# A change to a kernel

A Trainium2 kernel in raw Bass. Each change is traced through the code before it is run; then its result is given, and at the end why.

## The inputs

From the reference program:

~~~python
kernel_name = 'mk_vit_tower_cls_d1_tok_img768_r4_4bf7af'
~~~

The reference program's inputs, by name, type and shape:

~~~text
x: float32 [4, 3, 64, 64]
cls_tok: float32 [1, 1, 192]
L0_tok_W0: float32 [64, 48]
L0_tok_b0: float32 [64]
L0_tok_W1: float32 [64, 192]
L0_tok_b1: float32 [64]
L0_tok_W2: float32 [64, 768]
L0_tok_b2: float32 [64]
L0_tok_Wf: float32 [192, 192]
L0_tok_bf: float32 [192]
L0_tok_idx0: int32 [4096]
L0_tok_idx1: int32 [1024]
L0_tok_idx2: int32 [256]
L0_attn_w_qkv: float32 [192, 576]
L0_attn_w_proj: float32 [192, 192]
L0_attn_b_proj: float32 [192]
L0_ffn_router_w: float32 [192, 8]
L0_ffn_router_b: float32 [8]
L0_ffn_w1: float32 [8, 192, 512]
L0_ffn_w2: float32 [8, 192, 512]
L0_ffn_w3: float32 [8, 512, 192]
~~~

## The kernel

This version passes the check below. Parts that the changes do not touch are left out, as marked.

~~~python
from contextlib import ExitStack
import concourse.bass as bass
from concourse import mybir
ALU = mybir.AluOpType
ACT = mybir.ActivationFunctionType
AX_X = mybir.AxisListType.X
F32 = mybir.dt.float32
BF16 = mybir.dt.bfloat16
I32 = mybir.dt.int32
U32 = mybir.dt.uint32
B = 4
GRID = 64
CH = 3
GP = 16
N = GRID * GRID // GP
S = N + 1
C = 192
KH = C // 2
EMB = 64
H = 8
D = C // H
HG = 4
G = H // HG
HP = 32
GH = HG * D
P = 128
HALVES = N // P
TILES = B * HALVES + 1
CLS = TILES - 1
E = 8
HID = 512
HC = HID // P
ROW = C + 4
REG = (B * S + P - 1) // P * P
SLOTS = (B * S + E * (P - 1)) // P
STEPS = 4
assert (SLOTS - 3) % STEPS == 0
PAD_ROW = E * REG
NO_ROW = 1 << 20
EPS = 1e-5
SCALE = float(D) ** -0.5
G1 = 2
G2 = 8
N1, N2 = N // 4, N // 16
V0, V1, V2 = CH, CH * 4, CH * 16
L0, L1, L2 = GP * V0, GP * V1, GP * V2
GATHERS = GP // G2 + GP // G1 + HALVES * GP
COL1 = GP // G2
COL0 = COL1 + GP // G1
K_ID = 0
K_I1 = K_ID + P
K_MQ = K_I1 + 2 * HALVES * P
K_M8 = K_MQ + HG
K_SEL = K_M8 + G * H
K_E = K_SEL + G * P
K_BASE = K_E + E
K_TRI = K_BASE + E
K_ONE = K_TRI + P
K_J = K_ONE + P
NJ = REG // P
K_LE = K_J + E * NJ
K_S = K_LE + E * E
K_S128 = K_S + SLOTS * E
K_END = K_S128 + SLOTS
def build(nc, pix0, pix1, pix2, idx, lw, wft, lb, bf, cls_tok, wqkv, wproj, bproj, rw, rb, w1, w2, w3,
          consts, interp2, out):
    with ExitStack() as ctx:
        def sb(name, shape, dt=F32):
            return ctx.enter_context(nc.sbuf_tensor(name, shape, dt))
        area = sb("area", [P, 2 * H * HALVES * S])
        def carve(at, *shape):
            n = 1
            for size in shape[1:]:
                n *= size
            names = " ".join("abcd"[:len(shape) - 1])
            sizes = dict(zip("abcd", shape[1:]))
            return area[0:shape[0], at:at + n].rearrange(f"p ({names}) -> p {names}", **sizes), at + n
        def sem(name):
            return ctx.enter_context(nc.semaphore(name))
        scratch = nc.dram_tensor("routed_rows", (PAD_ROW + P, ROW), F32, kind="Internal").ap()
        psum = ctx.enter_context(nc.psum_tensor("psum", [P, 8, 512], F32))
        bank = [psum[:, i, :] for i in range(8)]
        k = sb("k", [P, K_END])
        ident = k[:, K_ID:K_ID + P]
        idx_sb = sb("idx_sb", [P, GATHERS], I32)
        lw_sb, at = carve(0, EMB, L0 + L1 + L2)
        wft_sb, at = carve(at, EMB, 3, C)
# ... lines 88 to 138 left out
        rpt = sb("rpt", [P, 2, S])
        part = sb("part", [P, S])
        ot = sb("ot", [P, B, G, S])
        rpc = sb("rpc", [P, 2, G, 2])
        rows = sb("rows", [P, TILES, ROW])
        h1 = rows[:, :, 0:C]
        rows_i = rows[:, :, :].bitcast(I32)
        stat2 = sb("stat2", [P, 2, 6])
        vare = sb("vare", [P, TILES])
        xn2 = sb("xn2", [P, 2, C])
        xt2 = sb("xt2", [KH, 2, 2, P])
        logits = sb("logits", [P, 2, E])
        top = sb("top", [P, 2, E])
        topi = sb("topi", [P, 2, E], U32)
        ntop = sb("ntop", [P, 2])
        prob_e = sb("prob_e", [P, 2, E])
        prob_s = sb("prob_s", [P, 2])
        chosen = sb("chosen", [P, TILES, E], BF16)
        place = sb("place", [P, 2, E])
        place2 = sb("place2", [P, 2, E])
        pos = sb("pos", [P, TILES])
        pos_i = sb("pos_i", [P, TILES], I32)
        empty = sb("empty", [P, 1, ROW])
        slot_f = sb("slot_f", [1, 2, SLOTS])
        slot_g = sb("slot_g", [1, SLOTS])
        slot_i = sb("slot_i", [1, 2, SLOTS], I32)
        xs, at = carve(0, P, SLOTS * ROW)
        xs_i = xs[:, :].bitcast(I32)
        xn3, at = carve(at, P, C)
        xt3, at = carve(at, KH, 2, P)
        gate, at = carve(at, P, HID)
        hid, at = carve(at, P, HID)
        hid_t, at = carve(at, P, HC, P)
        o_bf = sb("o_bf", [P, C], BF16)
        y, at = carve(at, P, C)
        y_row = sb("y_row", [P, 1], U32)
        nt, at = carve(at, 1, E * NJ + 6 * E)
        upto, at = carve(at, 1, E * E + E)
        le, at = carve(at, 1, SLOTS * E)
        wle, at = carve(at, 1, SLOTS * E)
        idx_in, lw_in, wft_in, k_in, int2_in, small_in, wqkv_in, attn_w_in, rout_w_in = (
            sem(n) for n in ("idx_in", "lw_in", "wft_in", "k_in", "int2_in", "small_in", "wqkv_in", "attn_w_in",
                             "rout_w_in"))
        w_in = [sem(f"w{e}_in") for e in range(E)]
        px2_in, px1_in = sem("px2_in"), sem("px1_in")
        px0_in = [sem(f"px0_in{i}") for i in range(HALVES)]
        px2_by_image, px1_by_image, px0_by_image = sem("px2_by_image"), sem("px1_by_image"), sem("px0_by_image")
        prep = sem("prep")
        consts_bf, lb_ready = sem("consts_bf"), sem("lb_ready")
        cw_mm, cw_ev = sem("cw_mm"), sem("cw_ev")
        clsn, cls_t, cls_ev, vcls_mm, vcls_ev = (sem(n) for n in ("clsn", "cls_t", "cls_ev", "vcls_mm", "vcls_ev"))
# ... lines 190 to 205 left out
        lg_mm, lg_ready, ntop_ready, pexp_ready, prob_ready, chosen_ready, rank_mm, place_ready, pos_ready = (
            sem(n) for n in ("lg_mm", "lg_ready", "ntop_ready", "pexp_ready", "prob_ready", "chosen_ready", "rank_mm",
                             "place_ready", "pos_ready"))
        row_ids, empty_ready, empty_out, row_out, cnt_mm, slots_ready = (
            sem(n) for n in ("row_ids", "empty_ready", "empty_out", "row_out", "cnt_mm", "slots_ready"))
        xs_in, xn3_ready, xt3_t, xt3_ev, up_mm, gate_ready, hid_ready, hid_t_t, hid_t_ev, down_mm, obf_ready, y_ready = (
            sem(n) for n in ("xs_in", "xn3_ready", "xt3_t", "xt3_ev", "up_mm", "gate_ready", "hid_ready", "hid_t_t",
                             "hid_t_ev", "down_mm", "obf_ready", "y_ready"))
        y_out, dve_done, h1_ready = (sem(n) for n in ("y_out", "dve_done", "h1_ready"))
        block = ctx.enter_context(nc.Block())
        MISC = (6, 7)
        HEADS = B * H
        PLAN = []
        for b in range(B):
            prev, nxt = b > 0, b + 1 < B
            PLAN += [
                [("ct", b)] + [("rk", b - 2)] * (b > 1),
                [("f", G * b - 1)] * prev + [("q", G * (b + 1))] * nxt,
                [("k", G * (b + 1))] * nxt,
                [("pj", b - 1)] * prev,
                [("q", G * (b + 1) + 1)] * nxt,
                [("f", G * b)] + [("k", G * (b + 1) + 1)] * nxt,
                [("cs", b + 1)] * nxt + [("xr", b - 1)] * prev,
                [("lg", b - 1)] * prev,
            ]
        PLAN += [[("rk", B - 2)], [("f", G * B - 1)], [],
                 [(kind, b) for kind in ("pj", "xr", "lg", "rk") for b in (B - 1, B)] + [("cn", 0)]]
        TURN_LAG = 2
        VALUES_LAG = 6
        FIRST = [(kind, g) for g in range(G) for kind in ("q", "k")] + [("cs", 0)]
        SPARE = {task: bank[MISC[i % 2]] for i, task in enumerate(FIRST + sum(PLAN, []))}
        def after_slots(eng, signal, s, each=1):
            if not (isinstance(s, int) and s == 0):
                eng.wait_ge(signal, s * each)
        @block.sync
        def _(sp):
            sp.dma_start(idx_sb[:, :], idx).then_inc(idx_in, 16)
            sp.dma_start(lw_sb[:, :], lw).then_inc(lw_in, 16)
            sp.dma_start(wft_sb[:, :, :], wft).then_inc(wft_in, 16)
            sp.dma_start(tok_l[L0:P, :, :, :].rearrange("p b h n -> p (b h n)"), interp2).then_inc(int2_in, 16)
            sp.dma_start(wqkv_sb[:, :, :], wqkv.rearrange("(p t) n -> p t n", t=2)).then_inc(wqkv_in, 16)
            sp.dma_start(wproj_sb[:, :, :], wproj).then_inc(attn_w_in, 16)
            sp.dma_start(rw_sb[:, :, :], rw.rearrange("(p t) n -> p t n", t=2)).then_inc(rout_w_in, 16)
            sp.dma_start(rb_sb[:, :], rb.broadcast_to([P, E])).then_inc(rout_w_in, 16)
            sp.wait_ge(empty_ready, 1)
            sp.wait_ge(px0_in[1], 16 * GP)
            for e in range(E):
                sp.dma_start(scratch[e * REG:(e + 1) * REG, :].rearrange("(p t) c -> p t c", p=P),
                             empty[:, :, :].broadcast_to([P, REG // P, ROW])).then_inc(empty_out, 16)
            sp.dma_start(scratch[PAD_ROW:PAD_ROW + P, :], empty[:, 0, :]).then_inc(empty_out, 16)
            for e in range(E):
                for i, w in enumerate((w1, w2)):
                    at = (2 * e + i) * 2 * HID
                    sp.dma_start(w12_sb[:, at:at + 2 * HID],
                                 w[e].rearrange("(p t) n -> p (t n)", t=2)).then_inc(w_in[e], 16)
                sp.dma_start(w3_sb[:, e * HC * C:(e + 1) * HC * C],
                             w3[e].rearrange("(p t) n -> p (t n)", t=HC)).then_inc(w_in[e], 16)
            sp.wait_ge(slots_ready, 1)
            sp.wait_ge(row_out, 16 * TILES)
            def load_slot(s):
                first = sp.value_load(slot_i[0:1, 1, bass.ds(s, 1)], min_val=0, max_val=PAD_ROW)
                after_slots(sp, xs_in, s, 16)
                sp.dma_start(xs[:, bass.ds(s * ROW, ROW)], scratch[bass.ds(first, P), :]).then_inc(xs_in, 16)
            load_slot(0)
            with sp.Fori(1, SLOTS) as s:
                load_slot(s)
        def tiles(b):
            return (HALVES * b, HALVES, P) if b < B else (CLS, 1, B)
        @block.gpsimd
        def _(pool):
            def gather(dst, src, col, signal):
                pool.indirect_dma_start(
                    out=dst, out_offset=None, in_=src,
                    in_offset=bass.IndirectOffsetOnAxis(ap=idx_sb[:, col:col + 1].bitcast(U32), axis=0),
                ).then_inc(signal, 16)
            def inverse_deviation(dst, var, n, signal):
                pool.tensor_tensor(dst, var, half_neg[:, 0:n][0:dst.shape[0]], ALU.pow).then_inc(signal, 1)
            pool.wait_ge(idx_in, 16)
            for g in range(GP // G2):
                gather(px2[:, g, :], pix2, g, px2_in)
            for g in range(GP // G1):
                gather(px1[:, g, :], pix1, COL1 + g, px1_in)
            pool.wait_ge(prep, 2)
            pool.wait_ge(var1_ready, 1)
            inverse_deviation(rstd1[0:B, CLS:TILES], mv1[0:B, CLS, 1:2], 1, rstd1_ready)
            for g in range(GP):
                gather(px0[:, g, :], pix0, COL0 + g, px0_in[0])
            for g in range(GP):
                if g == 13:
                    pool.wait_ge(var1_ready, 2)
                    inverse_deviation(rstd1[:, 0:B], mv1[:, 0:B, 1], B, rstd1_ready)
                gather(px0[:, GP + g, :], pix0, COL0 + GP + g, px0_in[1])
            pool.iota(rows_i[:, 0:CLS, C + 3], [[S, B], [P, HALVES]], base=1,
                      channel_multiplier=1).then_inc(row_ids, 1)
            pool.iota(rows_i[0:B, CLS, C + 3:C + 4], [[0, 1]], base=0, channel_multiplier=S).then_inc(row_ids, 1)
            pool.wait_ge(var1_ready, 3)
            inverse_deviation(rstd1[:, B:2 * B], mv1[:, B:2 * B, 1], B, rstd1_ready)
            def scatter(t, n):
                pool.indirect_dma_start(
                    out=scratch, out_offset=bass.IndirectOffsetOnAxis(ap=pos_i[0:n, t:t + 1].bitcast(U32), axis=0),
                    in_=rows[0:n, t, :], in_offset=None).then_inc(row_out, 16)
            def row_deviations(b):
                pool.wait_ge(var2_ready, b + 1)
                t, n, m = tiles(b)
                inverse_deviation(rows[0:m, t:t + n, C + 1], vare[0:m, t:t + n], n, rstd2_ready)
            def send_rows(b):
                t, n, m = tiles(b)
                pool.wait_ge(pos_ready, b + 1)
                pool.wait_ge(rstd2_ready, b + 1)
                pool.wait_ge(row_ids, 2)
                if b == 0:
                    pool.wait_ge(empty_out, 16 * (E + 1))
                for i in range(n):
                    scatter(t + i, m)
            def spread_queries(n):
                b, g = divmod(n, G)
                pool.wait_ge(q_in, n + 1)
                if b >= 2:
                    pool.wait_ge(sc_mm, H * (b - 1))
                for h in range(HG):
                    pool.tensor_scalar(q_head[:, b % 2, g, h, :], q_sb[:, 0:N], k[0:GH, K_MQ + h:K_MQ + h + 1], None,
                                       ALU.mult).then_inc(q_ev, 1)
            work = {"q": spread_queries, "pj": row_deviations, "rk": send_rows}
            for kind, n in FIRST + sum(PLAN, []):
                if kind in work:
                    work[kind](n)
            for s in range(SLOTS):
                pool.wait_ge(y_ready, s + 1)
                pool.indirect_dma_start(out=out, out_offset=bass.IndirectOffsetOnAxis(ap=y_row[:, 0:1], axis=0),
                                        in_=y[:, :], in_offset=None, bounds_check=B * S - 1,
                                        oob_is_err=False).then_inc(y_out, 16)
            pool.wait_ge(y_out, 16 * SLOTS)
        def probs_in(eng, hh):
            eng.wait_ge(pt_dve, (hh + 2) // 2)
            if hh >= 1:
                eng.wait_ge(pt_act, (hh + 1) // 2)
        @block.tensor
        def _(pe):
            def mm(dst, lhs, rhs, first, last):
                return pe.matmul(dst, lhs, rhs, start=first, stop=last)
            pe.wait_ge(lw_in, 16)
            pe.wait_ge(wft_in, 16)
            rounds = [[(0, L0, 0)], [(L0 + (L1 // G1) * g, L1 // G1, 1) for g in range(G1)]]
            rounds += [[(L0 + L1 + (L2 // G2) * g, L2 // G2, 2) for g in (j, j + 1)] for j in range(0, G2, 2)]
            for r, work in enumerate(rounds):
                if r >= 2:
                    pe.wait_ge(cw_ev, r - 1)
                for i, (at, m, level) in enumerate(work):
                    last = mm(bank[MISC[r % 2]][0:m, i * C:(i + 1) * C], lw_sb[:, at:at + m], wft_sb[:, level, :],
                              True, True)
                last.then_inc(cw_mm, 1)
            pe.wait_ge(k_in, 16)
            pe.wait_ge(clsn, 1)
            for t in range(2):
                last = pe.transpose(bank[5][0:KH, t * B:(t + 1) * B], xn1c[:, t:C:2], ident[0:B, 0:B])
            last.then_inc(cls_t, 1)
            pe.wait_ge(cls_ev, 1)
# ... lines 363 to 433 left out
            def queries_or_keys(kind, n, dst):
                b, g = divmod(n, G)
                at = (0 if kind == "q" else C) + g * GH
                for t in range(2):
                    last = mm(dst[0:GH, 0:S], wqkv_sb[:, t, at:at + GH], xt1[:, t, b, :], t == 0, t == 1)
                last.then_inc(q_mm if kind == "q" else k_mm, 1)
            def class_scores(b, dst):
                pe.wait_ge(qc_ev, G * (b + 1))
                pe.wait_ge(k_ev, G * (b + 1))
                for g in range(G):
                    last = mm(dst[0:H, 0:S], q_cls[:, b % 2, g, :], k_sb[:, b % 2, g, :], g == 0, g == G - 1)
                last.then_inc(csc_mm, 1)
            def class_turn(b, dst):
                pe.wait_ge(crp_ready, b + 1)
                for i in range(HALVES):
                    pe.transpose(dst[:, i * H:(i + 1) * H], probs_c[:, i * P:(i + 1) * P], ident[0:H, 0:H])
                for g in range(G):
                    last = mm(dst[:, 32 + 2 * g:34 + 2 * g], k[0:H, K_SEL + g * P:K_SEL + (g + 1) * P], rp_c[:, :],
                              True, True)
                last.then_inc(cp_t, 1)
            def scores(hh):
                b, h = divmod(hh, H)
                pe.wait_ge(q_ev, hh + 1)
                if h % HG == 0:
                    pe.wait_ge(k_ev, hh // HG + 1)
                if hh >= 2:
                    pe.wait_ge(exp_ready, 2 * (hh - 1))
                for i in range(HALVES):
                    last = mm(bank[2 * (hh % 2) + i][:, 0:S], q_head[:, b % 2, h // HG, h % HG, i * P:(i + 1) * P],
                              k_sb[:, b % 2, h // HG, :], True, True)
                last.then_inc(sc_mm, 1)
            def turn_probs(hh):
                h = hh % H
                pe.wait_ge(exp_ready, 2 * (hh + 1))
                if hh:
                    probs_in(pe, hh - 1)
                for i in range(HALVES):
                    for j in range(HALVES):
                        last = pe.transpose(bank[5][:, (j * HALVES + i) * P:(j * HALVES + i + 1) * P],
                                            probs[:, h, i, j * P:(j + 1) * P], ident)
                last.then_inc(p_t, 1)
# ... lines 475 to 487 left out
            def factors(n, dst):
                pe.wait_ge(rp_rows_ready, n + 1)
                for w in range(2):
                    for i in range(HALVES):
                        at = (w * HALVES + i) * P
                        last = pe.transpose(dst[:, at:at + P], rp_rows[:, w, i, :], ident)
                last.then_inc(rp_t, 1)
            def project(b, dst):
                if b < B:
                    pe.wait_ge(ot_ready, G * (b + 1))
                n = HALVES if b < B else 1
                for i in range(n):
                    for g in range(G):
                        lhs, m = (ot[:, b, g, i * P:(i + 1) * P], P) if b < B else (ot[:, :, g, N], B)
                        last = mm(dst[0:m, i * C:(i + 1) * C], lhs, wproj_sb[:, g, :], g == 0, g == G - 1)
                last.then_inc(proj_mm, 1)
            def turn_rows(b, dst):
                _, n, m = tiles(b)
                pe.wait_ge(xn2_ready, b + 1)
                for i in range(n):
                    for t in range(2):
                        last = pe.transpose(dst[0:KH, (i * 2 + t) * P:(i * 2 + t) * P + m], xn2[0:m, i, t:C:2],
                                            ident[0:m, 0:m])
                last.then_inc(xt2_t, 1)
            def route(b, dst):
                _, n, m = tiles(b)
                pe.wait_ge(xt2_ev, b + 1)
                for i in range(n):
                    for t in range(2):
                        last = mm(dst[0:m, i * E:(i + 1) * E], xt2[:, i, t, 0:m], rw_sb[:, t, :], t == 0, t == 1)
                last.then_inc(lg_mm, 1)
            def rank(b, dst):
                t0, n, m = tiles(b)
                pe.wait_ge(chosen_ready, b + 1)
                for i in range(n):
                    for before in range(t0 + i):
                        mm(dst[0:m, i * E:(i + 1) * E], one_bf[:, 0:m], chosen[:, before, :], before == 0, False)
                    last = mm(dst[0:m, i * E:(i + 1) * E], tri_bf[0:m, 0:m], chosen[0:m, t0 + i, :], t0 + i == 0, True)
                last.then_inc(rank_mm, 1)
            def count(_, dst):
                for t in range(TILES):
                    m = P if t < CLS else B
                    last = mm(dst[0:1, 0:E], one_bf[0:m, 0:1], chosen[0:m, t, :], t == 0, t == TILES - 1)
                last.then_inc(cnt_mm, 1)
            work = {
                "q": (lambda n, dst: queries_or_keys("q", n, dst), q_in), "k": (lambda n, dst: queries_or_keys("k", n, dst), k_ev),
                "cs": (class_scores, cexp_ready), "ct": (class_turn, cp_ev), "f": (factors, rp_ev),
                "pj": (project, h2_ready), "xr": (turn_rows, xt2_ev), "lg": (route, lg_ready), "rk": (rank, place_ready),
                "cn": (count, slots_ready),
            }
            last_turns = []
            def spare(kind, n):
                if len(last_turns) >= 2:
                    before, m = last_turns[-2]
                    pe.wait_ge(work[before][1], m + 1)
                last_turns.append((kind, n))
                work[kind][0](n, SPARE[kind, n])
            pe.wait_ge(rout_w_in, 16 * 2)
            pe.wait_ge(attn_w_in, 16 * 2)
            pe.wait_ge(consts_bf, 2)
            pe.wait_ge(v_ev, 2 * B)
            for task in FIRST:
                spare(*task)
            for hh in range(len(PLAN)):
                if hh < HEADS:
                    scores(hh)
                if TURN_LAG <= hh < HEADS + TURN_LAG:
                    turn_probs(hh - TURN_LAG)
                if hh >= VALUES_LAG and (hh - VALUES_LAG) % HG == 0:
                    values((hh - VALUES_LAG) // HG)
                for task in PLAN[hh]:
                    spare(*task)
            def slot_turn(s):
                pe.wait_ge(xn3_ready, s + 1)
                for t in range(2):
                    last = pe.transpose(bank[2][0:KH, t * P:(t + 1) * P], xn3[:, t:C:2], ident)
                last.then_inc(xt3_t, 1)
            def slot_up(s):
                e = pe.value_load(slot_i[0:1, 0, bass.ds(s, 1)], min_val=0, max_val=E - 1)
                pe.wait_ge(xt3_ev, s + 1)
                for i in range(2):
                    for t in range(2):
                        last = mm(bank[i][:, :], xt3[:, t, :],
                                  w12_sb[:, bass.ds(e * (4 * HID) + (i * 2 + t) * HID, HID)], t == 0, t == 1)
                last.then_inc(up_mm, 1)
            def slot_down(s):
                e = pe.value_load(slot_i[0:1, 0, bass.ds(s, 1)], min_val=0, max_val=E - 1)
                pe.wait_ge(hid_t_ev, s + 1)
                after_slots(pe, obf_ready, s)
                for c in range(HC):
                    last = mm(bank[4][:, 0:C], hid_t[:, c, :], w3_sb[:, bass.ds(e * (HC * C) + c * C, C)],
                              c == 0, c == HC - 1)
                last.then_inc(down_mm, 1)
            def slot_turn_hidden(s):
                pe.wait_ge(hid_ready, s + 1)
                for c in range(HC):
                    last = pe.transpose(bank[3][:, c * P:(c + 1) * P], hid[:, c:HID:HC], ident)
                last.then_inc(hid_t_t, 1)
            pe.wait_ge(slots_ready, 1)
            for e in range(E):
                pe.wait_ge(w_in[e], 16 * 3)
            slot_turn(0)
            slot_up(0)
            slot_turn(1)
            slot_turn_hidden(0)
            def slot_step(s):
                slot_up(s)
                slot_turn(s + 1)
                slot_down(s - 1)
                slot_turn_hidden(s)
            slot_step(1)
            with pe.Fori(0, (SLOTS - 3) // STEPS) as turn:
                for step in range(STEPS):
                    slot_step(turn * STEPS + 2 + step)
            slot_up(SLOTS - 1)
            slot_down(SLOTS - 2)
            slot_turn_hidden(SLOTS - 1)
            slot_down(SLOTS - 1)
        @block.scalar
        def _(act):
            act.dma_start(k[:, :], consts).then_inc(k_in, 16)
            act.dma_start(cls_x[:, :], cls_tok.broadcast_to([B, C])).then_inc(small_in, 16)
            act.dma_start(bf_sb[:, :], bf).then_inc(small_in, 16)
            act.dma_start(lb_sb[:, :], lb).then_inc(small_in, 16)
            act.dma_start(bproj_sb[:, :], bproj.broadcast_to([P, C])).then_inc(attn_w_in, 16)
            def copy(dst, src):
                return act.activation(dst, src, ACT.Copy)
            act.wait_ge(prep, 1)
            act.wait_ge(cw_mm, 1)
            copy(tok_r[0:L0, :], bank[MISC[0]][0:L0, 0:C]).then_inc(cw_ev, 1)
            act.wait_ge(cw_mm, 2)
            copy(c1[:, :, :], bank[MISC[1]][0:L1 // G1, 0:2 * C].rearrange("p (g c) -> p g c", g=2)).then_inc(cw_ev, 1)
            for j in range(G2 // 2):
                act.wait_ge(cw_mm, 3 + j)
                copy(c2[:, 2 * j:2 * j + 2, :],
                     bank[MISC[j % 2]][0:L2 // G2, 0:2 * C].rearrange("p (g c) -> p g c", g=2)).then_inc(cw_ev, 1)
            act.wait_ge(f2_mm, 1)
            copy(tok_r[EMB:P, :], bank[4][EMB:P, 0:C]).then_inc(f2_ev, 1)
            act.wait_ge(f1_mm, 1)
            copy(f1[:, :, :], bank[4][:, 0:2 * C].rearrange("p (g c) -> p g c", g=2)).then_inc(f1_ev, 1)
            act.wait_ge(prep, 5)
            def rows_turned(half, b):
                act.wait_ge(xt1_t, half * B + b + 1)
                copy(xt1[:, :, b, half * P:(half + 1) * P],
                     bank[MISC[b % 2]][0:KH, 0:2 * P].rearrange("p (t n) -> p t n", t=2)).then_inc(xt1_ev, 1)
            def values_made(half, b):
                act.wait_ge(v_mm, half * B + b + 1)
                copy(v_sb[:, b, half, :, 0:D],
                     bank[4 + b % 2][:, 0:C].rearrange("p (h d) -> p h d", h=H)).then_inc(v_ev, 1)
# ... lines 637 to 642 left out
            def queries(n, src):
                act.wait_ge(q_mm, n + 1)
                if n:
                    act.wait_ge(q_ev, HG * n)
                    act.wait_ge(qc_ev, n)
                act.activation(q_sb[:, :], src[0:GH, 0:S], ACT.Copy, scale=SCALE).then_inc(q_in, 1)
            def exps(hh):
                h = hh % H
                act.wait_ge(max_ready, hh + 1)
                if hh >= H:
                    act.wait_ge(p_t, hh - H + 1)
                    act.wait_ge(rp_ready, hh // HG - 1)
                for i in range(HALVES):
                    act.activation(probs[:, h, i, :], bank[2 * (hh % 2) + i][:, 0:S], ACT.Exp,
                                   bias=nmax[:, h, i:i + 1], accum_out=den[:, h, i:i + 1]).then_inc(exp_ready, 1)
            def turned_probs(hh):
                h = hh % H
                act.wait_ge(p_t, hh + 1)
                if hh >= H:
                    act.wait_ge(pv_mm, hh // HG - G + 1)
                copy(pt[:, h, :, 0:N], bank[5][:, :].rearrange("p (j n) -> p j n", j=2)).then_inc(pt_act, 1)
            def class_exps(b, src):
                act.wait_ge(cmax_ready, b + 1)
                if b:
                    act.wait_ge(cp_t, b)
                act.activation(probs_c[:, :], src[0:H, 0:S], ACT.Exp, bias=nmax_c[:, :],
                               accum_out=den_c[:, :]).then_inc(cexp_ready, 1)
            def factors(n, src):
                act.wait_ge(rp_t, n + 1)
                if n:
                    act.wait_ge(ot_ready, n)
                copy(rpt[:, :, 0:N], src[:, :].rearrange("p (w n) -> p w n", w=2)).then_inc(rp_ev, 1)
            def turned_rows(b, src):
                _, n, m = tiles(b)
                act.wait_ge(xt2_t, b + 1)
                if b:
                    act.wait_ge(lg_mm, b)
                src = src[0:KH, :].rearrange("p (i t n) -> p i t n", i=2, t=2)
                copy(xt2[:, 0:n, :, 0:m], src[:, 0:n, :, 0:m]).then_inc(xt2_ev, 1)
            def route_exps(b, _):
                _, n, m = tiles(b)
                act.wait_ge(ntop_ready, b + 1)
                if b:
                    act.wait_ge(prob_ready, b)
                for i in range(n):
                    act.activation(prob_e[0:m, i, :], logits[0:m, i, :], ACT.Exp, bias=ntop[0:m, i:i + 1],
                                   accum_out=prob_s[0:m, i:i + 1]).then_inc(pexp_ready, 1)
            work = {"q": queries, "cs": class_exps, "f": factors, "xr": turned_rows, "rk": route_exps}
            def tasks(plan):
                for kind, n in plan:
                    if kind in work:
                        work[kind](n, SPARE[kind, n])
            act.wait_ge(k_in, 16)
            tasks(FIRST)
            for hh in range(len(PLAN)):
                if hh < HEADS:
                    exps(hh)
                if TURN_LAG <= hh < HEADS + TURN_LAG and hh % 2 == 1:
                    turned_probs(hh - TURN_LAG)
                tasks(PLAN[hh])
            def slot_turned(s):
                act.wait_ge(xt3_t, s + 1)
                copy(xt3[:, :, :], bank[2][0:KH, 0:2 * P].rearrange("p (t n) -> p t n", t=2)).then_inc(xt3_ev, 1)
            def slot_gate(s):
                act.wait_ge(up_mm, s + 1)
                act.activation(gate[:, :], bank[0][:, :], ACT.Silu).then_inc(gate_ready, 1)
            def slot_result(s):
                act.wait_ge(down_mm, s + 1)
                after_slots(act, y_ready, s)
                copy(o_bf[:, :], bank[4][:, 0:C]).then_inc(obf_ready, 1)
            def slot_turned_hidden(s):
                act.wait_ge(hid_t_t, s + 1)
                copy(hid_t[:, :, :], bank[3][:, :].rearrange("p (c n) -> p c n", c=HC)).then_inc(hid_t_ev, 1)
            slot_turned(0)
            slot_gate(0)
            slot_turned(1)
            slot_turned_hidden(0)
            def slot_step(s):
                slot_gate(s)
                slot_turned(s + 1)
                slot_result(s - 1)
                slot_turned_hidden(s)
            slot_step(1)
            with act.Fori(0, (SLOTS - 3) // STEPS) as turn:
                for step in range(STEPS):
                    slot_step(turn * STEPS + 2 + step)
            slot_gate(SLOTS - 1)
            slot_result(SLOTS - 2)
            slot_turned_hidden(SLOTS - 1)
            slot_result(SLOTS - 1)
        @block.vector
        def _(dve):
            done = [0]
            def then(ins):
                done[0] += 1
                ins.then_inc(dve_done, 1)
                dve.wait_ge(dve_done, done[0])
            dve.memset(tok_r[:, :], 0.0).then_inc(prep, 1)
            dve.memset(half_neg[:, :], -0.5).then_inc(prep, 1)
            then(dve.memset(empty[:, :, :], 0.0))
            dve.memset(empty[:, :, C + 3:C + 4].bitcast(I32), NO_ROW).then_inc(empty_ready, 1)
            then(dve.memset(wv_pad[:, :, :, :], 0.0))
            dve.wait_ge(wqkv_in, 16)
            dve.memset(nmax[:, :, :], 0.0).then_inc(prep, 1)
            dve.tensor_copy(wv_pad[:, :, :, 0:D],
                            wqkv_sb[:, :, 2 * C:3 * C].rearrange("p t (h d) -> p t h d", h=H)).then_inc(prep, 1)
            dve.memset(v_sb[:, :, :, :, :], 0.0).then_inc(prep, 1)
            dve.wait_ge(k_in, 16)
            dve.tensor_copy(tri_bf[:, :], k[:, K_TRI:K_TRI + P]).then_inc(consts_bf, 1)
            dve.tensor_copy(one_bf[:, :], k[:, K_ONE:K_ONE + P]).then_inc(consts_bf, 1)
            dve.wait_ge(small_in, 16 * 3)
            dve.tensor_copy(lb_rep[:, :, :], lb_sb[:, :].unsqueeze(2).broadcast_to([EMB, 3, B * N2])).then_inc(lb_ready, 1)
            dve.wait_ge(attn_w_in, 16 * 2)
            def residual(tile, t, m, src):
                dve.tensor_tensor(h1[0:m, tile, :], src, bproj_sb[0:m, :], ALU.add).then_inc(h1_ready, 1)
                then(dve.bn_stats(stat1[0:m, t, :], src))
                then(dve.bn_aggr(mv1[0:m, t, :], stat1[0:m, t, :]))
            def plus_eps(t, n, m):
                dve.tensor_scalar(mv1[0:m, t:t + n, 1], mv1[0:m, t:t + n, 1], EPS, None, ALU.add).then_inc(var1_ready, 1)
            def by_image(dst, src, signal):
                dve.tensor_copy(dst.rearrange("p b (g v) -> p g b v", g=src.shape[1]),
                                src.rearrange("p g (b v) -> p g b v", b=B)).then_inc(signal, 1)
            def turned(dst, groups, rows_n, wait, signal):
                dve.wait_ge(wait, 1)
                dve.tensor_copy(dst.rearrange("p g b m -> p b g m"),
                                bank[5][0:rows_n, :].rearrange("p (b g m) -> p b g m", b=B, g=groups)).then_inc(signal, 1)
# ... lines 769 to 802 left out
            def class_query(n, _):
                b, g = divmod(n, G)
                dve.wait_ge(q_in, n + 1)
                if b >= 2:
                    dve.wait_ge(csc_mm, b - 1)
                dve.tensor_scalar(q_cls[:, b % 2, g, :], k[0:GH, K_M8 + g * H:K_M8 + (g + 1) * H], q_sb[:, N:S],
                                  None, ALU.mult).then_inc(qc_ev, 1)
            def keys(n, src):
                b, g = divmod(n, G)
                dve.wait_ge(k_mm, n + 1)
                if b >= 2:
                    dve.wait_ge(sc_mm, H * (b - 1))
                    dve.wait_ge(csc_mm, b - 1)
                dve.tensor_copy(k_sb[:, b % 2, g, :], src[0:GH, 0:S]).then_inc(k_ev, 1)
            def class_max(b, src):
                dve.wait_ge(csc_mm, b + 1)
                if b:
                    dve.wait_ge(cexp_ready, b)
                dve.tensor_reduce(nmax_c[:, :], src[0:H, 0:S], AX_X, ALU.max, negate=True).then_inc(cmax_ready, 1)
            def class_factors(b):
                dve.wait_ge(cexp_ready, b + 1)
                if b:
                    dve.wait_ge(cp_t, b)
                then(dve.reciprocal(rp_c[:, 0:1], den_c[:, :]))
                dve.tensor_scalar(rp_c[:, 1:2], probs_c[:, N:S], rp_c[:, 0:1], None, ALU.mult).then_inc(crp_ready, 1)
            def class_turned(b, src):
                dve.wait_ge(cp_t, b + 1)
                dve.tensor_copy(rpc[:, b % 2, :, :],
                                src[:, 32:32 + 2 * G].rearrange("p (g w) -> p g w", g=G)).then_inc(rpc_ready, 1)
                if b:
                    dve.wait_ge(col_ready, b)
                dve.tensor_copy(col[:, :, :], src[:, 0:HALVES * H].rearrange("p (j h) -> p j h", j=HALVES))\
                   .then_inc(cp_ev, 1)
            def class_columns(b):
                dve.wait_ge(cp_ev, b + 1)
                if b:
                    dve.wait_ge(pv_mm, G * b)
                dve.tensor_copy(pt[:, :, :, N].rearrange("p h j -> p j h"), col[:, :, :]).then_inc(col_ready, 1)
            def maxes(hh):
                h = hh % H
                dve.wait_ge(sc_mm, hh + 1)
                if hh >= H:
                    dve.wait_ge(exp_ready, 2 * (hh - H + 1))
                at = 2 * (hh % 2)
                dve.tensor_reduce(nmax[:, h, :], psum[:, at:at + HALVES, 0:S], AX_X, ALU.max, negate=True)\
                   .then_inc(max_ready, 1)
            def turned_probs(hh):
                h = hh % H
                dve.wait_ge(p_t, hh + 1)
                if hh >= H:
                    dve.wait_ge(pv_mm, hh // HG - G + 1)
                dve.tensor_copy(pt[:, h, :, 0:N], bank[5][:, :].rearrange("p (j n) -> p j n", j=2)).then_inc(pt_dve, 1)
# ... lines 855 to 879 left out
            def second_residual(b, src):
# ... lines 881 to 885 left out
                for i in range(n):
                    then(dve.bn_stats(stat2[0:m, i, :], rows[0:m, t + i, 0:C]))
                    then(dve.bn_aggr(rows[0:m, t + i, C:C + 2], stat2[0:m, i, :]))
                dve.tensor_scalar(vare[0:m, t:t + n], rows[0:m, t:t + n, C + 1], EPS, None, ALU.add)\
                   .then_inc(var2_ready, 1)
            def second_norm(b):
                t, n, m = tiles(b)
                dve.wait_ge(rstd2_ready, b + 1)
                if b:
                    dve.wait_ge(xt2_t, b)
                for i in range(n):
                    last = dve.tensor_scalar(xn2[0:m, i, :], rows[0:m, t + i, 0:C], rows[0:m, t + i, C:C + 1],
                                             rows[0:m, t + i, C + 1:C + 2], ALU.subtract, ALU.mult)
                last.then_inc(xn2_ready, 1)
            def choose(b, src):
# ... lines 901 to 909 left out
                then(last)
                dve.tensor_scalar(ntop[0:m, 0:n], top[0:m, 0:n, 0], -1.0, None, ALU.mult).then_inc(ntop_ready, 1)
                for i in range(n):
                    last = dve.max_index(topi[0:m, i, :], top[0:m, i, :], logits[0:m, i, :])
                then(last)
                for i in range(n):
                    last = dve.tensor_scalar(chosen[0:m, t + i, :], k[0:m, K_E:K_E + E], topi[0:m, i, 0:1], None,
                                             ALU.is_equal)
                last.then_inc(chosen_ready, 1)
# ... lines 919 to 927 left out
                dve.wait_ge(pexp_ready, min(HALVES * (b + 1), TILES))
                dve.reciprocal(rows[0:m, t:t + n, C + 2], prob_s[0:m, 0:n]).then_inc(prob_ready, 1)
                dve.tensor_copy(pos_i[0:m, t:t + n], pos[0:m, t:t + n]).then_inc(pos_ready, 1)
            def fill_slots(_, src):
                dve.wait_ge(cnt_mm, 1)
                one = k[0:1, :]
                def grid(at, a, c):
                    return one[:, at:at + a * c].rearrange("p (a c) -> p a c", a=a)
                over = nt[:, 0:E * NJ].rearrange("p (a c) -> p a c", a=E)
                n_slots, step, end = (nt[:, E * NJ + i * E:E * NJ + (i + 1) * E] for i in range(3))
                then(dve.tensor_tensor(over, src[0:1, 0:E].unsqueeze(2).broadcast_to([1, E, NJ]), grid(K_J, E, NJ),
                                       ALU.is_gt))
                then(dve.tensor_reduce(n_slots, over, AX_X, ALU.add))
                sums = upto[:, 0:E * E].rearrange("p (a c) -> p a c", a=E)
                then(dve.tensor_tensor(sums, n_slots.unsqueeze(1).broadcast_to([1, E, E]), grid(K_LE, E, E), ALU.mult))
                then(dve.tensor_reduce(end, sums, AX_X, ALU.add))
                le_g = le[:, :].rearrange("p (a c) -> p a c", a=SLOTS)
                then(dve.tensor_tensor(le_g, end.unsqueeze(1).broadcast_to([1, SLOTS, E]), grid(K_S, SLOTS, E),
                                       ALU.is_le))
                then(dve.tensor_reduce(slot_f[:, 0, :], le_g, AX_X, ALU.add))
                then(dve.tensor_scalar(step, n_slots, -float(P), float(REG), ALU.mult, ALU.add))
                wle_g = wle[:, :].rearrange("p (a c) -> p a c", a=SLOTS)
                then(dve.tensor_tensor(wle_g, le_g, step.unsqueeze(1).broadcast_to([1, SLOTS, E]), ALU.mult))
                then(dve.tensor_reduce(slot_f[:, 1, :], wle_g, AX_X, ALU.add))
                then(dve.tensor_tensor(slot_g[:, :], slot_f[:, 1, :], one[:, K_S128:K_S128 + SLOTS], ALU.add))
                dve.tensor_scalar(slot_i[:, 0, :], slot_f[:, 0, :], float(E - 1), None, ALU.min)
                dve.tensor_scalar(slot_i[:, 1, :], slot_g[:, :], float(PAD_ROW), None, ALU.min).then_inc(slots_ready, 1)
            work = {"q": class_query, "k": keys, "cs": class_max, "ct": class_turned,
                    "pj": second_residual, "lg": choose, "rk": place_rows, "cn": fill_slots}
            dve.wait_ge(rout_w_in, 16 * 2)
            for kind, n in FIRST:
                work[kind](n, SPARE[kind, n])
            class_factors(0)
            for hh in range(len(PLAN)):
                if hh < HEADS:
                    maxes(hh)
                if hh < HEADS - 1 and hh % H == 7:
                    class_factors(hh // H + 1)
                if TURN_LAG <= hh < HEADS + TURN_LAG and hh % 2 == 0:
                    turned_probs(hh - TURN_LAG)
                if HG <= hh <= HEADS and hh % HG == 0:
                    ratios(hh // HG - 1)
                if hh >= VALUES_LAG and (hh - VALUES_LAG) % HG == 0:
                    finish_group((hh - VALUES_LAG) // HG)
                if hh < HEADS and hh % H == 3:
                    class_columns(hh // H)
                if H < hh < HEADS and hh % H == 5:
                    second_norm(hh // H - 1)
                for kind, n in PLAN[hh]:
                    if kind == "xr" and hh > HEADS:
                        second_norm(n)
                    if kind in work:
                        work[kind](n, SPARE[kind, n])
            def slot_norm(s):
                dve.wait_ge(xs_in, (s + 1) * 16)
                after_slots(dve, xt3_t, s)
                dve.tensor_scalar(xn3[:, :], xs[:, bass.ds(s * ROW, C)], xs[:, bass.ds(s * ROW + C, 1)],
                                  xs[:, bass.ds(s * ROW + C + 1, 1)], ALU.subtract, ALU.mult).then_inc(xn3_ready, 1)
            def slot_hidden(s):
                dve.wait_ge(gate_ready, s + 1)
                after_slots(dve, hid_t_t, s)
                dve.tensor_tensor(hid[:, :], gate[:, :], bank[1][:, :], ALU.mult).then_inc(hid_ready, 1)
            def slot_rows(s):
                dve.wait_ge(obf_ready, s + 1)
                after_slots(dve, y_out, s, 16)
                dve.tensor_copy(y_row[:, :], xs_i[:, bass.ds(s * ROW + C + 3, 1)])
                dve.scalar_tensor_tensor(out=y[:, :], in0=o_bf[:, :], scalar=xs[:, bass.ds(s * ROW + C + 2, 1)],
                                         in1=xs[:, bass.ds(s * ROW, C)], op0=ALU.mult, op1=ALU.add)\
                   .then_inc(y_ready, 1)
            slot_norm(0)
            slot_norm(1)
            slot_hidden(0)
            def slot_step(s):
                slot_norm(s + 1)
                slot_hidden(s)
                slot_rows(s - 1)
            slot_step(1)
            with dve.Fori(0, (SLOTS - 3) // STEPS) as turn:
                for step in range(STEPS):
                    slot_step(turn * STEPS + 2 + step)
            slot_hidden(SLOTS - 1)
            slot_rows(SLOTS - 2)
            slot_rows(SLOTS - 1)
def shape_constants():
    import numpy as np
    k = np.zeros((P, K_END), np.float32)
    p = np.arange(P)
    k[:, K_ID:K_ID + P] = np.eye(P)
    def interpolation(m):
        at = np.clip((np.arange(N) + 0.5) * (m / N) - 0.5, 0.0, m - 1)
        lo = np.floor(at).astype(int)
        w = np.zeros((m, N), np.float32)
        np.add.at(w, (lo, np.arange(N)), 1.0 - (at - lo))
        np.add.at(w, (np.minimum(lo + 1, m - 1), np.arange(N)), at - lo)
        return w
    w1, w2 = interpolation(N1), interpolation(N2)
    for odd in range(2):
        k[odd * N1:(odd + 1) * N1, K_I1 + odd * N:K_I1 + (odd + 1) * N] = w1
    for h in range(HG):
        k[h * D:(h + 1) * D, K_MQ + h] = 1.0
        for g in range(G):
            k[h * D:(h + 1) * D, K_M8 + g * H + g * HG + h] = 1.0
    for g in range(G):
        for h in range(HG):
            k[g * HG + h, K_SEL + g * P + h * HP:K_SEL + g * P + (h + 1) * HP] = 1.0
    k[:, K_E:K_E + E] = np.arange(E)
    k[:, K_BASE:K_BASE + E] = np.arange(E) * REG
    k[:, K_TRI:K_TRI + P] = p[:, None] < p[None, :]
    k[:, K_ONE:K_ONE + P] = 1.0
    k[0, K_J:K_J + E * NJ] = np.tile(np.arange(NJ) * P, E)
    k[0, K_LE:K_LE + E * E] = (np.arange(E)[None, :] <= np.arange(E)[:, None]).ravel()
    k[0, K_S:K_S + SLOTS * E] = np.repeat(np.arange(SLOTS), E)
    k[0, K_S128:K_S128 + SLOTS] = np.arange(SLOTS) * P
    two = np.zeros((P - L0, B, N), np.float32)
    for b in range(B):
        two[EMB - L0 + b * N2:EMB - L0 + (b + 1) * N2, b] = w2
    return k, two.reshape(P - L0, B * N)
def kernel(x, cls_tok, L0_tok_W0, L0_tok_b0, L0_tok_W1, L0_tok_b1, L0_tok_W2, L0_tok_b2, L0_tok_Wf, L0_tok_bf,
           L0_tok_idx0, L0_tok_idx1, L0_tok_idx2, L0_attn_w_qkv, L0_attn_w_proj, L0_attn_b_proj, L0_ffn_router_w,
           L0_ffn_router_b, L0_ffn_w1, L0_ffn_w2, L0_ffn_w3):
    import concourse.bacc as bacc
    import numpy as np
    from concourse.bass_utils import run_bass_kernel_spmd
    x = np.asarray(x)
    def patches(p):
        n = GRID // p
        t = x.reshape(B, CH, n, p, n, p).transpose(2, 4, 0, 3, 5, 1)
        return t.reshape(n * n, B * p * p * CH)
    idx0, idx1, idx2 = (np.asarray(a) for a in (L0_tok_idx0, L0_tok_idx1, L0_tok_idx2))
    idx = np.concatenate([
# ... lines 1058 to 1077 left out
    args = [nc.dram_tensor(name, a.shape, mybir.dt.from_np(a.dtype), kind="ExternalInput").ap()
            for name, a in arrays.items()]
    out = nc.dram_tensor("out", (B * S, C), F32, kind="ExternalOutput").ap()
    build(nc, *args, out)
    got = run_bass_kernel_spmd(nc, [arrays], core_ids=[0]).results[0]["out"]
    return got.reshape(B, S, C)
~~~

## The check

Each version is built for the chip and then run in the instruction-level simulator with its race detector on. The run must end, and the outputs must be finite and agree with the reference within bounds. A version can fail by a data race, a semaphore race, a deadlock, NaN or inf, wrong values, a read of memory that it has not written, or a refusal by the build. The simulator fills memory that was never written with NaN and refuses most reads of bytes that still belong to an earlier tile.

## Change 1, to the kernel above

~~~diff
--- before.py
+++ after.py
@@ -33,8 +33,9 @@
 ROW = C + 4
 REG = (B * S + P - 1) // P * P
 SLOTS = (B * S + E * (P - 1)) // P
-STEPS = 4
-assert (SLOTS - 3) % STEPS == 0
+MIN_SLOTS = (B * S + P - 1) // P
+STEPS = 3
+assert (MIN_SLOTS - 3) % STEPS == 0
 PAD_ROW = E * REG
 NO_ROW = 1 << 20
 EPS = 1e-5
@@ -161,7 +162,7 @@
         empty = sb("empty", [P, 1, ROW])
         slot_f = sb("slot_f", [1, 2, SLOTS])
         slot_g = sb("slot_g", [1, SLOTS])
-        slot_i = sb("slot_i", [1, 2, SLOTS], I32)
+        slot_i = sb("slot_i", [1, 3, SLOTS], I32)
         xs, at = carve(0, P, SLOTS * ROW)
         xs_i = xs[:, :].bitcast(I32)
         xn3, at = carve(at, P, C)
@@ -237,6 +238,17 @@
         def after_slots(eng, signal, s, each=1):
             if not (isinstance(s, int) and s == 0):
                 eng.wait_ge(signal, s * each)
+        def used_slots(eng):
+            eng.wait_ge(slots_ready, 1)
+            return eng.value_load(slot_i[0:1, 2, 0:1], min_val=MIN_SLOTS, max_val=SLOTS)
+        def while_used(eng, used, s, step, finish, state=None):
+            if s == SLOTS:
+                finish(s - 1, state)
+                return
+            with eng.If(used == s):
+                finish(s - 1, state)
+            with eng.If(used > s):
+                while_used(eng, used, s + 1, step, finish, step(s, state))
         @block.sync
         def _(sp):
             sp.dma_start(idx_sb[:, :], idx).then_inc(idx_in, 16)
@@ -329,12 +341,15 @@
             for kind, n in FIRST + sum(PLAN, []):
                 if kind in work:
                     work[kind](n)
-            for s in range(SLOTS):
+            def slot_out(s, _=None):
                 pool.wait_ge(y_ready, s + 1)
                 pool.indirect_dma_start(out=out, out_offset=bass.IndirectOffsetOnAxis(ap=y_row[:, 0:1], axis=0),
                                         in_=y[:, :], in_offset=None, bounds_check=B * S - 1,
                                         oob_is_err=False).then_inc(y_out, 16)
-            pool.wait_ge(y_out, 16 * SLOTS)
+            used = used_slots(pool)
+            for s in range(MIN_SLOTS):
+                slot_out(s)
+            while_used(pool, used, MIN_SLOTS, slot_out, lambda s, _: pool.wait_ge(y_out, 16 * (s + 1)))
         def probs_in(eng, hh):
             eng.wait_ge(pt_dve, (hh + 2) // 2)
             if hh >= 1:
@@ -562,16 +577,16 @@
                 for t in range(2):
                     last = pe.transpose(bank[2][0:KH, t * P:(t + 1) * P], xn3[:, t:C:2], ident)
                 last.then_inc(xt3_t, 1)
-            def slot_up(s):
-                e = pe.value_load(slot_i[0:1, 0, bass.ds(s, 1)], min_val=0, max_val=E - 1)
+            def expert_of(s):
+                return pe.value_load(slot_i[0:1, 0, bass.ds(s, 1)], min_val=0, max_val=E - 1)
+            def slot_up(s, e):
                 pe.wait_ge(xt3_ev, s + 1)
                 for i in range(2):
                     for t in range(2):
                         last = mm(bank[i][:, :], xt3[:, t, :],
                                   w12_sb[:, bass.ds(e * (4 * HID) + (i * 2 + t) * HID, HID)], t == 0, t == 1)
                 last.then_inc(up_mm, 1)
-            def slot_down(s):
-                e = pe.value_load(slot_i[0:1, 0, bass.ds(s, 1)], min_val=0, max_val=E - 1)
+            def slot_down(s, e):
                 pe.wait_ge(hid_t_ev, s + 1)
                 after_slots(pe, obf_ready, s)
                 for c in range(HC):
@@ -583,26 +598,31 @@
                 for c in range(HC):
                     last = pe.transpose(bank[3][:, c * P:(c + 1) * P], hid[:, c:HID:HC], ident)
                 last.then_inc(hid_t_t, 1)
-            pe.wait_ge(slots_ready, 1)
+            used = used_slots(pe)
             for e in range(E):
                 pe.wait_ge(w_in[e], 16 * 3)
+            def slot_step(s, experts):
+                before, e = experts
+                slot_up(s, e)
+                if not isinstance(s, int) or s + 1 < SLOTS:
+                    slot_turn(s + 1)
+                slot_down(s - 1, before)
+                following = e, (expert_of(s + 1) if not isinstance(s, int) or s + 1 < SLOTS else e)
+                slot_turn_hidden(s)
+                return following
             slot_turn(0)
-            slot_up(0)
+            experts = expert_of(0), expert_of(1)
+            slot_up(0, experts[0])
             slot_turn(1)
             slot_turn_hidden(0)
-            def slot_step(s):
-                slot_up(s)
-                slot_turn(s + 1)
-                slot_down(s - 1)
-                slot_turn_hidden(s)
-            slot_step(1)
-            with pe.Fori(0, (SLOTS - 3) // STEPS) as turn:
+            experts = slot_step(1, experts)
+            slot_step(2, experts)
+            with pe.Fori(0, (MIN_SLOTS - 3) // STEPS) as turn:
+                experts = expert_of(turn * STEPS + 2), expert_of(turn * STEPS + 3)
                 for step in range(STEPS):
-                    slot_step(turn * STEPS + 2 + step)
-            slot_up(SLOTS - 1)
-            slot_down(SLOTS - 2)
-            slot_turn_hidden(SLOTS - 1)
-            slot_down(SLOTS - 1)
+                    experts = slot_step(turn * STEPS + 3 + step, experts)
+            experts = expert_of(MIN_SLOTS - 1), expert_of(MIN_SLOTS)
+            while_used(pe, used, MIN_SLOTS, slot_step, lambda s, experts: slot_down(s, experts[0]), experts)
         @block.scalar
         def _(act):
             act.dma_start(k[:, :], consts).then_inc(k_in, 16)
@@ -713,23 +733,23 @@
             def slot_turned_hidden(s):
                 act.wait_ge(hid_t_t, s + 1)
                 copy(hid_t[:, :, :], bank[3][:, :].rearrange("p (c n) -> p c n", c=HC)).then_inc(hid_t_ev, 1)
+            used = used_slots(act)
             slot_turned(0)
             slot_gate(0)
             slot_turned(1)
             slot_turned_hidden(0)
-            def slot_step(s):
+            def slot_step(s, _=None):
                 slot_gate(s)
-                slot_turned(s + 1)
+                if not isinstance(s, int) or s + 1 < SLOTS:
+                    slot_turned(s + 1)
                 slot_result(s - 1)
                 slot_turned_hidden(s)
             slot_step(1)
-            with act.Fori(0, (SLOTS - 3) // STEPS) as turn:
+            slot_step(2)
+            with act.Fori(0, (MIN_SLOTS - 3) // STEPS) as turn:
                 for step in range(STEPS):
-                    slot_step(turn * STEPS + 2 + step)
-            slot_gate(SLOTS - 1)
-            slot_result(SLOTS - 2)
-            slot_turned_hidden(SLOTS - 1)
-            slot_result(SLOTS - 1)
+                    slot_step(turn * STEPS + 3 + step)
+            while_used(act, used, MIN_SLOTS, slot_step, lambda s, _: slot_result(s))
         @block.vector
         def _(dve):
             done = [0]
@@ -950,6 +970,7 @@
                 then(dve.tensor_tensor(wle_g, le_g, step.unsqueeze(1).broadcast_to([1, SLOTS, E]), ALU.mult))
                 then(dve.tensor_reduce(slot_f[:, 1, :], wle_g, AX_X, ALU.add))
                 then(dve.tensor_tensor(slot_g[:, :], slot_f[:, 1, :], one[:, K_S128:K_S128 + SLOTS], ALU.add))
+                dve.tensor_copy(slot_i[:, 2, 0:1], end[:, E - 1:E])
                 dve.tensor_scalar(slot_i[:, 0, :], slot_f[:, 0, :], float(E - 1), None, ALU.min)
                 dve.tensor_scalar(slot_i[:, 1, :], slot_g[:, :], float(PAD_ROW), None, ALU.min).then_inc(slots_ready, 1)
             work = {"q": class_query, "k": keys, "cs": class_max, "ct": class_turned,
@@ -994,20 +1015,21 @@
                 dve.scalar_tensor_tensor(out=y[:, :], in0=o_bf[:, :], scalar=xs[:, bass.ds(s * ROW + C + 2, 1)],
                                          in1=xs[:, bass.ds(s * ROW, C)], op0=ALU.mult, op1=ALU.add)\
                    .then_inc(y_ready, 1)
+            used = used_slots(dve)
             slot_norm(0)
             slot_norm(1)
             slot_hidden(0)
-            def slot_step(s):
-                slot_norm(s + 1)
+            def slot_step(s, _=None):
+                if not isinstance(s, int) or s + 1 < SLOTS:
+                    slot_norm(s + 1)
                 slot_hidden(s)
                 slot_rows(s - 1)
             slot_step(1)
-            with dve.Fori(0, (SLOTS - 3) // STEPS) as turn:
+            slot_step(2)
+            with dve.Fori(0, (MIN_SLOTS - 3) // STEPS) as turn:
                 for step in range(STEPS):
-                    slot_step(turn * STEPS + 2 + step)
-            slot_hidden(SLOTS - 1)
-            slot_rows(SLOTS - 2)
-            slot_rows(SLOTS - 1)
+                    slot_step(turn * STEPS + 3 + step)
+            while_used(dve, used, MIN_SLOTS, slot_step, lambda s, _: slot_rows(s))
 def shape_constants():
     import numpy as np
     k = np.zeros((P, K_END), np.float32)
~~~

### Trace

1. The diff, hunk by hunk.
 - Constants: `MIN_SLOTS` is added, `STEPS` goes from 4 to 3, and the assert changes.
 - `slot_i` grows from `[1, 2, SLOTS]` to `[1, 3, SLOTS]`.
 - `used_slots` (wait on `slots_ready`, `value_load` of `slot_i[0:1, 2, 0:1]`) and the recursive `while_used` are added.
 - Pool: the fixed loop of scatters becomes `MIN_SLOTS` scatters plus `while_used`.
 - PE: expert loads move out of `slot_up` and `slot_down` into `expert_of`, carried as a pair. Banks 0 to 4 keep their roles.
 - Scalar: `used_slots`, one more unrolled step, a shorter loop, `while_used`.
 - Vector, `fill_slots`: a `tensor_copy` into `slot_i[:, 2, 0:1]`.
 - Vector, slot part: the same restructuring as scalar.

2. Constants. N = 4096/16 = 256, S = 257, B*S = 1028. REG = 1152 and NJ = 9. SLOTS = (1028 + 1016)//128 = 15. MIN_SLOTS = 1155//128 = 9. The assert gives (9 - 3) % 3 = 0, and the loop makes two turns.

3. Is the range 9 to 15 right for the count? `over` marks count > 128*j for j = 0..8, so `n_slots` sums to ceil(count/128) per expert. `chosen` comes from `topi[..., 0:1]` compared with expert numbers, so 1028 rows are spread over 8 experts. The total of the ceilings is at least 9 and at most 15. `end[E-1]` uses the last row of `K_LE`, where every entry is 1, so it holds that total. The bounds of `value_load` hold.

4. Who writes the new word before it is read? `dve.tensor_copy(slot_i[:, 2, 0:1], end[:, E - 1:E])` is a [1, 1] fp32 to int32 copy within SBUF, legal for VectorE. Its source was closed by `then(dve.tensor_reduce(end, ...))`, which waits on `dve_done`. The increment sits two instructions later on the third write, `.then_inc(slots_ready, 1)`. Does that cover the first write? The Trainium skill's VectorE page says the next op does not start until the pipe empties, but warns that this drain is no visibility fence for a same-engine read-after-write.

5. Following that warning: the read of word 2 is not the next DVE op. Two further DVE ops are issued, and the reader waits for completion of the last. `slot_i[:, 0, :]`, written one op before the signal, is read behind the same wait. The remaining words of row 2 are never written, but only element 0 is read.

6. Do the new waits on `slots_ready` block work that `fill_slots` needs? Pool reaches `used_slots` after all `FIRST` and `PLAN` work, scalar after its last `tasks(PLAN[hh])`, and PE after issuing `cn`. DVE reaches it after `fill_slots` itself. `fill_slots` needs only `cnt_mm`, which PE gives before its own wait. No cycle; every wait is for value 1 of a semaphore incremented once.

7. First trips. PE: turn 0, load experts 0 and 1, up 0, turn 1, hidden turn 0. Step 1 then does up 1 with `experts[1]`, turn 2, down 0 with `before` = expert 0, load expert 2, hidden turn 1, and returns (e1, e2). Step 2 uses e2 for up and e1 for down. Scalar and vector make steps 1 and 2 as well, so xt3, gate and norm counts agree.

8. The loop. Turn 0 covers s = 3, 4, 5 and turn 1 covers 6, 7, 8. At the top the pair is `expert_of(turn * 3 + 2), expert_of(turn * 3 + 3)`: experts 2 and 3, then 5 and 6, which are s - 1 and s. Inside, each step loads s + 1, the last being 9, within 15. After the loop the pair is reloaded as experts 8 and 9, so no value from inside the loop body is used outside it.

9. Is slot 9 safe when used = 9? Step 8 does `slot_norm(9)`, `slot_turn(9)` and `slot_turned(9)` regardless. Sync still runs `load_slot` for all 15 slots, so `xs_in` reaches 160. An unused slot has `slot_g` at least PAD_ROW, clamped to PAD_ROW, whose 128 rows were zeroed by the `empty[:, 0, :]` DMA. The norm works on finite data and nothing waits on a missing partner.

10. Exit at used = 9. PE: `slot_down(8, e8)` waits `hid_t_ev` 9 (scalar step 8) and `obf_ready` 8 (`slot_result(7)`, step 8). Scalar: `slot_result(8)` waits `down_mm` 9 and `y_ready` 8, given by vector's `slot_rows(7)` in step 8. Vector: `slot_rows(8)` waits `obf_ready` 9 and `y_out` 128. Pool has nine scatters, 0 to 8, and waits 144. All counts meet.

11. A middle exit, used = 12. The recursion runs steps 9, 10 and 11, then `If(used == 12)` finishes slot 11. State entering s = 12 is (e11, e12), and `experts[0]` is e11. Pool scatters 9 to 11 and waits 192. After the inner `If` closes, the outer levels hold no more code, so no finish runs twice: at level 9, `used == 9` was false and `used > 9` taken.

12. The last exit, used = 15. At s = 14 the guards `s + 1 < SLOTS` skip turn, norm and turned for 15 on all three engines; `following` is (e14, e14). Then `s == SLOTS` calls `slot_down(14, e14)`, and pool waits 240. This matches the removed tail: up 14, down 13, hidden turn 14, down 14.

13. Do bank and buffer reuses keep their waits? `slot_up(s)` overwrites banks 0 and 1. `xt3_ev` s + 1 follows `slot_gate(s - 1)` on scalar, and `slot_turn_hidden(s - 1)` waited `hid_ready` s, after vector read bank 1. `slot_down` on bank 4 waits `obf_ready`. `slot_turn(s + 1)` on bank 2 follows `xt3_ev` s + 1. Bank 3 is rewritten after `slot_down(s - 1)` waited `hid_t_ev` s. All retained.

14. Does a skipped tail leave something unordered? The unused loads land in their own `xs` columns, which nobody else touches after `slots_ready`; each but the last is awaited by sync. The last may complete after the other engines finish, but no output reads it. Every real row lies in a used slot, so `out` is fully written.

15. Builder matters: `If` with `used == s` and nested values rests on the builder, and the Trainium skill does not say. `slot_i` grows by 60 bytes. `choose` and `place_rows` are partly left out and unchanged.

16. Forecast: no race, missing count or uninitialised read followed from the printed lines. The riskiest new access is the load of `slot_i[0:1, 2, 0:1]` on four engines, closed by `.then_inc(slots_ready, 1)` two DVE ops after its write. A pass is expected; the remaining doubt is the builder's handling of the nested conditionals.

Verdict before the run: it passes the check (chance of passing: 83 in 100).

### Result

The version failed with a semaphore race.

~~~text
SemaphoreRace: The program ends on core 0 but no engine of the core is ordered after these semaphore increments. Wait for each on core 0 before the program ends (a plain Pool drain also waits for Pool's own DMAs):
  semaphore $201 xs_in: SP (I-144) (incremented it to 240)
~~~

## Trying a fix

Step 14 already noted the unawaited load. SP's final `load_slot(14)` raises `xs_in` to 240, but its wait covers only 224. Previously `slot_norm(14)` on DVE always waited for 240; `while_used` now may skip that. SP itself can wait for 240 before ending, since SP issues every load whatever count `used` holds.

~~~diff
--- before.py
+++ after.py
@@ -282,4 +282,5 @@
             with sp.Fori(1, SLOTS) as s:
                 load_slot(s)
+            sp.wait_ge(xs_in, 16 * SLOTS)
         def tiles(b):
             return (HALVES * b, HALVES, P) if b < B else (CLS, 1, B)
~~~

All 15 loads are issued unconditionally, each adding 16, so `xs_in` always reaches 240 and the new wait on SP can be met. It is the last instruction of SP's section, so it holds back no other engine's section and cannot close a cycle. The message lists only `xs_in`; `y_out` is awaited by Pool on every exit. What remains is a second fault behind this one, such as compute increments like `xt3_ev` at 10 that nothing awaits on an early exit. Chance of passing: 92 in 100.

The patched version passed the check.

The run confirms that the missing wait for 240 was the fault, and that a compute increment left unawaited on the exit taken, such as the last one of `xt3_ev`, is not reported (its value is 10 only where `used` is 9, and the count of this run is not printed); the patched version was not run on a chip. The patch cures the fault: the last load has landed before SP ends. It gives up only SP's early finish. A wait in vector's `finish` would also do.

## Why change 1 failed

The rule comes from the message: some engine must be ordered after each such increment before the program ends. Before the change, vector's fixed trip count supplied that order. After it, `slot_norm(14)` runs only where `used` is 14 or 15, so the report shows that this run used at most 13 slots.

On a chip, no output of this run depends on that load. The Trainium skill's DMA page asks that a DMA semaphore be 0 at first use; harm from an increment arriving after the end is unclear and not run.

The trace in hindsight. Step 14 reached the place and dismissed it: "each but the last is awaited by sync. The last may complete after the other engines finish, but no output reads it." Judging only whether data is read assumed that a DMA left in flight at the end is acceptable. The printed code gave a hint the other way: pool closes its own queue with `pool.wait_ge(y_out, 16 * SLOTS)`, and its replacement `finish` keeps that drain, while SP had none.

Step 10 had earlier checked the exit at 9 used slots for PE, scalar, vector and pool, but left SP out. There vector's last `xs_in` wait is 160, from `slot_norm(9)`. Step 9 says only that `xs_in` "reaches 160", which is the value that norm needs, not the total. Step 16's forecast that no race followed from the printed lines is false for the same reason.

Two remarks are loose without causing the failure: step 9 calls the pad rows zeroed, but their column `C + 3` holds `NO_ROW`, which `slot_norm` does not read; and step 14 says nobody else touches the unused columns, yet `slot_norm` reads those of the first unused slot, after its `xs_in` wait.

To carry over. When a change makes a consumer's trip count depend on run-time data while a DMA producer keeps its fixed count, compare the final value of the DMA's semaphore with the largest wait left on the shortest path, even for data that no output uses.
